# A change to a kernel

A Trainium2 kernel in Tile for eight cores. Each change is traced through the code before it is run; then its result is given, and at the end why.

## The inputs

From the reference program:

~~~python
kernel_name = 'mk_xattn_ffn_d1_seqx_r8_776fa1'
_drawn_inputs = setup_float32
def setup_float32(seed: int=0):
    np.random.seed(seed)
    _w = jnp.asarray
    def _rec_inputs():
        import jax
        import jax.numpy as jnp
        _rk = jax.random.key(0)
        x = 7.22e-05 + 1 * jax.random.normal(jax.random.fold_in(_rk, 1), (16, 128, 256), jnp.float32)
        _lenS = 128 - jax.random.randint(jax.random.fold_in(_rk, 7), (16,), 0, max(1, 128 // 4) + 1, jnp.int32)
        _lenS2 = 128 - jax.random.randint(jax.random.fold_in(_rk, 8), (16,), 0, max(1, 128 // 4) + 1, jnp.int32)
        _ctx_512P = jax.random.normal(jax.random.fold_in(_rk, 11), (16, 16, 64), jnp.float32)
        _ctx_512c = jax.random.dirichlet(jax.random.fold_in(_rk, 511), 0.3 * jnp.ones((16,), jnp.float32), (16, 128))
        _ctx_512t = jnp.einsum('bsk,bkd->bsd', _ctx_512c, _ctx_512P)
        _ctx_512t = _ctx_512t * jax.lax.rsqrt(jnp.mean(jnp.square(_ctx_512t)) + 1e-12) * 0.953939
        ctx_512 = -0.000514642 + 1.00011 * (_ctx_512t + 0.3 * jax.random.normal(jax.random.fold_in(_rk, 611), (16, 128, 64), jnp.float32))
        return (x, ctx_512)
    x, ctx_512 = _rec_inputs()
    def _L0_xattn_setup():
        import jax, jax.numpy as jnp
        import numpy as np
        import math
        NUM_Q_HEADS = 32
        NUM_KV_HEADS = 8
        key = jax.random.key(0)
        k1, k2, k3 = jax.random.split(key, 3)
        B, S, E = (2, 256, 256)
        kv_E = NUM_KV_HEADS * (E // NUM_Q_HEADS)
        q = jax.random.normal(k1, (B, S, E), dtype=jnp.float32)
        k = jax.random.normal(k2, (B, S, kv_E), dtype=jnp.float32)
        v = jax.random.normal(k3, (B, S, kv_E), dtype=jnp.float32)
        return {'q': q, 'k': k, 'v': v}
    _L0_xattn_all = _L0_xattn_setup()
    _L0_xattn_in = {k: v for k, v in _L0_xattn_all.items() if k in ()}
    del _L0_xattn_all
    def _L0_ffn_setup():
        import jax, jax.numpy as jnp
        import numpy as np
        NUM_ACT = 2
        key = jax.random.key(0)
        k1, k2, k3, k4, k5 = jax.random.split(key, 5)
        B, S, D, I, E = (4, 64, 256, 512, 8)
        x = jax.random.normal(k1, (B, S, D), dtype=jnp.float32)
        gate_w = jax.random.normal(k2, (E, D), dtype=jnp.float32) * 0.02
        w1 = jax.random.normal(k3, (E, I, D), dtype=jnp.float32) * 0.02
        w2 = jax.random.normal(k4, (E, D, I), dtype=jnp.float32) * 0.02
        w3 = jax.random.normal(k5, (E, I, D), dtype=jnp.float32) * 0.02
        return {'x': x, 'gate_w': gate_w, 'w1': w1, 'w2': w2, 'w3': w3}
    _L0_ffn_all = _L0_ffn_setup()
    _L0_ffn_in = {k: v for k, v in _L0_ffn_all.items() if k in ('gate_w', 'w1', 'w2', 'w3')}
    del _L0_ffn_all
    return {'x': x, 'ctx_512': ctx_512, 'L0_ffn_gate_w': _L0_ffn_in['gate_w'], 'L0_ffn_w1': _L0_ffn_in['w1'], 'L0_ffn_w2': _L0_ffn_in['w2'], 'L0_ffn_w3': _L0_ffn_in['w3']}
def setup_float32(seed=0):
    import zlib
    import numpy as np
    out = dict(_drawn_inputs(seed))
    spreads = {}
    factors = {'L0_ffn_gate_w': 5.254, 'L0_ffn_w1': 4.615, 'L0_ffn_w2': 4.568, 'L0_ffn_w3': 4.567}
    for name, (base, spread) in spreads.items():
        noise = np.random.default_rng([zlib.crc32(name.encode()), seed]).standard_normal(out[name].shape)
        drawn = base * np.exp(spread * noise) if base else spread * noise
        out[name] = jnp.asarray(drawn.astype(out[name].dtype))
    for name, factor in factors.items():
        out[name] = (out[name] * factor).astype(out[name].dtype)
    return out
def setup_inputs():
    return {k: jnp.asarray(v).astype(jnp.bfloat16) for k, v in setup_float32(0).items()}
~~~

## The kernel

This version passes the check below.

~~~python
import numpy as np
import ml_dtypes
from concourse import bass, mybir
AF = mybir.ActivationFunctionType
OP = mybir.AluOpType
AX = mybir.AxisListType
F32 = mybir.dt.float32
F16 = mybir.dt.float16
I32 = mybir.dt.int32
BF = mybir.dt.bfloat16
PSUM = bass.MemoryType.PSUM
R8 = ("core_a", "core_b", "hbm")
SCALE = float(1.0 / np.sqrt(8.0))
K2MAX = 198.0
def input_shard_spec():
    return {
        "x": (R8, None, None),
        "ctx_512": (R8, None, None),
        "L0_ffn_w1": (R8, None, None),
        "L0_ffn_w2": (R8, None, None),
        "L0_ffn_w3": (R8, None, None),
    }
def slow_path(tc, S):
    nc = tc.nc
    V, A, T, G = nc.vector, nc.scalar, nc.tensor, nc.gpsimd
    xs, cs, idf, gT, wall = S["xs"], S["cs"], S["idf"], S["gT"], S["wall"]
    with tc.tile_pool(name="sl", bufs=1) as sl, tc.tile_pool(name="sps", bufs=1, space=PSUM) as sp:
        q = sl.tile([128, 2, 256], F32, name="sq")
        kf = sl.tile([128, 2, 64], F32, name="skf")
        o = sl.tile([128, 2, 256], F32, name="so")
        mv = sl.tile([128, 2, 2], F32, name="smv")
        st = sl.tile([128, 6], F32, name="sst")
        r = sl.tile([128, 2], F32, name="sr")
        x1 = sl.tile([128, 2, 256], F32, name="sx1")
        xT = sl.tile([128, 2, 2, 128], BF, name="sxT")
        xT32 = sl.tile([128, 2, 2, 128], F32, name="sxT32")
        gt = sl.tile([128, 2, 8], F32, name="sgt")
        def ln(dst, src):
            for b in range(2):
                V.bn_stats(st[:], src[:, b, :])
                V.bn_aggr(mv[:, b, :], st[:])
            V.tensor_scalar(r[:], mv[:, :, 1], 1e-5, None, OP.add)
            for b in range(2):
                G.tensor_tensor(r[:, b:b + 1], r[:, b:b + 1], S["mh"], OP.pow)
            for b in range(2):
                V.tensor_scalar(dst[:, b, :], src[:, b, :], mv[:, b, 0:1], r[:, b:b + 1], OP.subtract, OP.mult)
        ln(q, xs)
        V.tensor_copy(kf[:], cs[:])
        qt = sl.tile([8, 5, 128], F32, name="sqt")
        mx = sl.tile([128, 4], F32, name="smx")
        pe = sl.tile([128, 4, 128], F32, name="spe")
        pt = sl.tile([128, 4, 128], F32, name="spt")
        sm = sl.tile([128, 4], F32, name="ssm")
        xk = sl.tile([128, 40], F32, name="sxk")
        ov = sl.tile([128, 32], F32, name="sov")
        ps5 = sp.tile([8, 4, 128], F32, name="sps5")
        ps6 = sp.tile([8, 128], F32, name="sps6")
        pss = sp.tile([128, 4, 128], F32, name="spss")
        pso = sp.tile([128, 4, 8], F32, name="spso")
        for b in range(2):
            with tc.For_i(0, 8, 1) as kh:
                V.tensor_copy(xk[:, 0:32], q[:, b, bass.ds(kh * 32, 32)])
                V.tensor_copy(xk[:, 32:40], kf[:, b, bass.ds(kh * 8, 8)])
                for g in range(4):
                    T.transpose(ps5[:, g, :], xk[:, g * 8:g * 8 + 8], idf)
                T.transpose(ps6[:], xk[:, 32:40], idf)
                V.tensor_copy(qt[:, 0:4, :], ps5[:])
                V.tensor_copy(qt[:, 4, :], ps6[:])
                for g in range(4):
                    T.matmul(pss[:, g, :], qt[:, g, :], qt[:, 4, :], start=True, stop=True)
                V.reduce_max(mx[:], pss[:], axis=AX.X)
                V.tensor_tensor(pe[:], pss[:], mx[:].unsqueeze(2).to_broadcast([128, 4, 128]), OP.subtract)
                A.activation(pe[:], pe[:], AF.Exp, scale=SCALE)
                V.reduce_sum(sm[:], pe[:], axis=AX.X)
                V.reciprocal(sm[:], sm[:])
                for g in range(4):
                    T.transpose(pss[:, g, :], pe[:, g, :], idf)
                V.tensor_copy(pt[:], pss[:])
                for g in range(4):
                    T.matmul(pso[:, g, :], pt[:, g, :], xk[:, 32:40], start=True, stop=True)
                V.tensor_tensor(ov[:].rearrange("p (g d) -> p g d", d=8), pso[:],
                                sm[:].unsqueeze(2).to_broadcast([128, 4, 8]), OP.mult)
                V.tensor_copy(o[:, b, bass.ds(kh * 32, 32)], ov[:])
        V.tensor_tensor(x1[:], o[:], xs[:], OP.add)
        ln(q, x1)
        tp = sp.tile([128, 2, 128], F32, name="stp")
        lg = sp.tile([128, 8], F32, name="slg")
        m8 = sl.tile([128, 8], F32, name="sm8")
        ex = sl.tile([128, 8], F32, name="sex")
        dn = sl.tile([128, 1], F32, name="sdn")
        for b in range(2):
            for k in range(2):
                T.transpose(tp[:, k, :], q[:, b, k * 128:(k + 1) * 128], idf)
            V.tensor_copy(xT32[:, :, b, :], tp[:])
            V.tensor_copy(xT[:, :, b, :], tp[:])
            for k in range(2):
                T.matmul(lg[:], xT32[:, k, b, :], gT[:, k, :], start=(k == 0), stop=(k == 1))
            V.max(m8[:], lg[:])
            V.tensor_scalar(ex[:], lg[:], m8[:, 0:1], None, OP.subtract)
            A.activation(ex[:], ex[:], AF.Exp)
            V.scalar_tensor_tensor(gt[:, b, :], lg[:], m8[:, 1:2], ex[:], OP.is_ge, OP.mult)
            V.reduce_sum(dn[:], gt[:, b, :], axis=AX.X)
            V.reciprocal(dn[:], dn[:])
            V.tensor_scalar(gt[:, b, :], gt[:, b, :], dn[:], None, OP.mult)
        we = sl.tile([128, 4, 768], BF, name="swe")
        ge = sl.tile([128, 2], F32, name="sge")
        s1 = sl.tile([128, 256], BF, name="ss1")
        hT = sl.tile([128, 4, 256], BF, name="shT")
        h13 = sp.tile([128, 2, 256], F32, name="sh13")
        yp = sp.tile([128, 2, 256], F32, name="syp")
        with tc.For_i(0, 8, 1) as e:
            for c in range(4):
                V.tensor_copy(we[:, c, :], wall[c][:, bass.ds(e, 1), :].rearrange("p o f -> p (o f)"))
            V.tensor_copy(ge[:], gt[:, :, bass.ds(e, 1)].rearrange("p b o -> p (b o)"))
            for c in range(4):
                for j in range(2):
                    for k in range(2):
                        T.matmul(h13[:, j, :], we[:, c, (j * 2 + k) * 128:(j * 2 + k + 1) * 128],
                                 xT[:, k].rearrange("p b t -> p (b t)"), start=(k == 0), stop=(k == 1))
                A.activation(s1[:], h13[:, 0, :], AF.Silu)
                V.tensor_tensor(hT[:, c, :], h13[:, 1, :], s1[:], OP.mult)
            for b in range(2):
                for c in range(4):
                    T.matmul(yp[:, b, :], hT[:, c, b * 128:(b + 1) * 128], we[:, c, 512:768], start=(c == 0), stop=(c == 3))
                V.scalar_tensor_tensor(x1[:, b, :], yp[:, b, :], ge[:, b:b + 1], x1[:, b, :], OP.mult, OP.add)
        for b in range(2):
            V.tensor_copy(S["ob"][b][:], x1[:, b, :])
def kernel(tc, ins, outs):
    nc = tc.nc
    x, ctx, gate = ins["x"], ins["ctx_512"], ins["L0_ffn_gate_w"]
    w1, w2, w3 = ins["L0_ffn_w1"], ins["L0_ffn_w2"], ins["L0_ffn_w3"]
    out = outs[0]
    V, A, T, G = nc.vector, nc.scalar, nc.tensor, nc.gpsimd
    ET = mybir.EngineType
    eye = np.eye(128, dtype=np.float32)
    up = np.triu(np.ones((128, 128), np.float32))
    one = np.ones((128, 128), np.float32)
    iot = np.tile(np.arange(1, 129, dtype=np.float32)[None], (128, 1))
    gm = np.zeros((128, 4), np.float32)
    for p in range(128):
        gm[p, (p // 8) % 4] = 1.0
    ca_d = nc.inline_tensor(eye.astype(np.float16), name="c_a")
    cs_d = nc.inline_tensor(np.concatenate([gm, np.full((128, 1), -0.5, np.float32), np.full((128, 1), np.e, np.float32), eye[:, 0:8]], 1).copy(), name="c_s")
    cb_d = nc.inline_tensor(np.concatenate([eye, up, one, iot], 1).astype(ml_dtypes.bfloat16), name="c_b")
    cf_d = nc.inline_tensor(eye.copy(), name="c_f")
    with tc.tile_pool(name="sb", bufs=1) as sb, tc.tile_pool(name="wk", bufs=2) as wk:
        cs = sb.tile([128, 2, 64], BF, name="cs")
        nc.scalar.dma_start(out=cs[:], in_=ctx.rearrange("b p d -> p b d"))
        xs = sb.tile([128, 2, 256], BF, name="xs")
        nc.sync.dma_start(out=xs[:], in_=x.rearrange("b p d -> p b d"))
        cm4 = sb.tile([128, 14], F32, name="cm4")
        nc.scalar.dma_start(out=cm4[:], in_=cs_d[:])
        idh = sb.tile([128, 128], F16, name="idh")
        nc.sync.dma_start(out=idh[:], in_=ca_d[:])
        gw = sb.tile([8, 256], BF, name="gw")
        nc.sync.dma_start(out=gw[:], in_=gate[:, :])
        w1n = sb.tile([128, 4, 256], BF, name="w1n")
        w3n = sb.tile([128, 4, 256], BF, name="w3n")
        w2n = sb.tile([128, 2, 512], BF, name="w2n")
        cb = sb.tile([128, 512], BF, name="cb")
        cf = sb.tile([128, 128], F32, name="cf")
        nc.sync.dma_start(out=cb[:], in_=cb_d[:])
        nc.gpsimd.dma_start(out=w1n[:], in_=w1.rearrange("e (c p) d -> p (e c) d", p=128))
        nc.sync.dma_start(out=w3n[:], in_=w3.rearrange("e (c p) d -> p (e c) d", p=128))
        nc.gpsimd.dma_start(out=w2n[:], in_=w2.rearrange("e (c p) i -> p (e c) i", p=128))
        nc.sync.dma_start(out=cf[:], in_=cf_d[:])
        idb, upt, ones, iota = cb[:, 0:128], cb[:, 128:256], cb[:, 256:384], cb[:, 384:512]
        idf, mh, ebase, id8 = cf[:], cm4[:, 4:5], cm4[:, 5:6], cm4[0:8, 6:14]
        wmine = [sb.tile([128, 768], BF, name=f"wmine{c}") for c in range(4)]
        wall = [sb.tile([128, 8, 768], BF, name=f"wall{c}") for c in range(4)]
        qT = [sb.tile([128, 2, 128], F16, name=f"qT{b}") for b in range(2)]
        kpad = [[sb.tile([128, 4, 128], F16, name=f"kpad{b}{h}") for h in range(2)] for b in range(2)]
        va = sb.tile([128, 2, 8, 9], BF, name="va")
        gT = sb.tile([128, 2, 8], F32, name="gT")
        x1 = sb.tile([128, 2, 256], F32, name="x1")
        xn = [sb.tile([128, 256], BF, name=f"xn{b}") for b in range(2)]
        mk = [sb.tile([128, 8], BF, name=f"mk{b}") for b in range(2)]
        gb = [sb.tile([128, 8], BF, name=f"gb{b}") for b in range(2)]
        P = [sb.tile([128, 8, 128], BF, name=f"P{b}") for b in range(2)]
        ST = [sb.tile([128, 8, 128], BF, name=f"ST{b}") for b in range(2)]
        xg = [sb.tile([128, 2, 512], BF, name=f"xg{h}") for h in range(2)]
        gsl = sb.tile([128, 8], F32, name="gsl")
        ob = [sb.tile([128, 256], BF, name=f"ob{b}") for b in range(2)]
        flag = sb.tile([128, 1], F32, name="flag")
        flags = sb.tile([128, 8, 1], F32, name="flags")
        redo = sb.tile([1, 1], I32, name="redo")
        warm = sb.tile([128, 512], BF, name="warm")
        lgh = [sb.tile([128, 8], F32, name=f"lgh{b}") for b in range(2)]
        m8 = [sb.tile([128, 8], F32, name=f"m8{b}") for b in range(2)]
        r2 = [sb.tile([128, 1], F32, name=f"r2{b}") for b in range(2)]
        mv2 = [sb.tile([128, 2], F32, name=f"mv2{b}") for b in range(2)]
        st2 = [sb.tile([128, 2, 6], F32, name=f"st2{b}") for b in range(2)]
        kmx = sb.tile([1, 1], F32, name="kmx")
        V.memset(warm[:], 0.0)
        G.memset(va[:], 1.0)
        G.memset(flag[:], 0.0)
        ged = [sb.tile([128, 1], F32, name=f"ged{b}") for b in range(2)]
        def gates_a(b):
            d = wk.tile([128, 1], F32, name="gd")
            V.tensor_scalar(d[:], m8[b][:, 1:2], m8[b][:, 0:1], r2[b][:], OP.subtract, OP.mult)
            G.tensor_tensor(ged[b][:], ebase, d[:], OP.pow)
        def gates_b(b):
            g1 = wk.tile([128, 1], F32, name="gg1")
            g2 = wk.tile([128, 1], F32, name="gg2")
            t = wk.tile([128, 8], F32, name="gt")
            V.tensor_scalar(g1[:], ged[b][:], 1.0, None, OP.add)
            V.reciprocal(g1[:], g1[:])
            V.tensor_tensor(g2[:], ged[b][:], g1[:], OP.mult)
            V.tensor_tensor(g1[:], g1[:], g2[:], OP.subtract)
            V.tensor_scalar(t[:], lgh[b][:], m8[b][:, 0:1], g1[:], OP.is_ge, OP.mult)
            V.scalar_tensor_tensor(gb[b][:], mk[b][:], g2[:], t[:], OP.mult, OP.add)
        with tc.tile_pool(name="ps_tr", bufs=1, space=PSUM) as ptr, \
             tc.tile_pool(name="ps_sc", bufs=2, space=PSUM) as psc, \
             tc.tile_pool(name="ps_av", bufs=2, space=PSUM) as pav, \
             tc.collective(replica_groups=[list(range(8))], shared_outs=[w[:] for w in wall], sems=4) as cc, \
             tc.manual_schedule(engines={ET.PE, ET.Activation, ET.DVE, ET.Pool}):
            sm = ptr.tile([128, 512], F32, name="sm")
            nc.scalar.preload_act_table(AF.Exp)
            def dummy(n, dst, w=240, o=144):
                for _ in range(n):
                    T.matmul(dst[:, o:o + w], warm[:, 0:128], warm[:, 0:w], start=True, stop=True)
            dummy(7, sm, 512, 0)
            def w_tr(c):
                tp = ptr.tile([128, 768], BF, name="tr")
                for wi, wn in ((0, w1n), (1, w3n)):
                    for k in range(2):
                        T.transpose(tp[:, (wi * 2 + k) * 128:(wi * 2 + k + 1) * 128], wn[:, c, k * 128:(k + 1) * 128], idb)
                for k in range(2):
                    T.transpose(tp[:, 512 + k * 128:640 + k * 128], w2n[:, k, c * 128:(c + 1) * 128], idb)
                return tp
            def w_send(c, tp, eng):
                (A.copy if eng is A else V.tensor_copy)(wmine[c][:], tp[:])
                return cc.remote_dma_broadcast_einops(wall[c][:], wmine[c][:], remote_sem=cc.sems[c], repeat="R p f -> S p R f")
            csr = cs[:].rearrange("p b (k d) -> p b k d", d=8)
            kd = [wk.tile([128, 8, 4, 8], F16, name="kd") for b in range(2)]
            mv = [wk.tile([128, 2], F32, name="mv") for b in range(2)]
            rs1 = [wk.tile([128, 1], F32, name="rs1") for b in range(2)]
            kps, qps = {}, {}
            def kdup(b):
                V.tensor_copy(kd[b][:], csr[:, b].unsqueeze(2).to_broadcast([128, 8, 4, 8]))
            def ktr(b):
                for hf in range(2):
                    kps[b, hf] = pav.tile([128, 128], F16, name="ops")
                    T.transpose(kps[b, hf][:], kd[b][:, hf * 4:(hf + 1) * 4, :, :].rearrange("p k s d -> p (k s d)"), idh[:])
            def kmul(b, hf, gs, act=False):
                for g in gs:
                    if act:
                        A.activation(kpad[b][hf][:, g], kps[b, hf][:], AF.Copy, scale=cm4[:, g:g + 1])
                    else:
                        V.tensor_scalar(kpad[b][hf][:, g], kps[b, hf][:], cm4[:, g:g + 1], None, OP.mult)
            def qtr(b, pool, nm, copy):
                qps = pool.tile([128, 2, 128], F16, name=nm)
                for hf in range(2):
                    T.transpose(qps[:, hf, :], q[b][:, hf * 128:(hf + 1) * 128], idh[:])
                copy(qT[b][:], qps[:])
            scs, pts, opss = {}, {}, {}
            def qk(i):
                b, hf, rp = i // 4, (i // 2) % 2, i % 2
                sc = scs[i] = psc.tile([128, 2, 512], F32, name="sc")
                for g in range(4):
                    for rr in range(2):
                        r = rp * 2 + rr
                        T.matmul(sc[:, rr, g * 128:(g + 1) * 128],
                                 kpad[b][hf][32 * r:32 * r + 32, g, :],
                                 qT[b][32 * r:32 * r + 32, hf, :],
                                 start=True, stop=True, tile_position=(32 * r, 0))
            def ex(i):
                pts[i] = wk.tile([128, 2, 512], BF, name="pT", bufs=4)
                A.activation(pts[i][:], scs[i][:], AF.Exp, scale=SCALE)
            def new_ops(h):
                if h not in opss:
                    opss[h] = pav.tile([128, 512], F32, name="ops")
                return opss[h]
            def o9(h):
                return opss[h][:, 0:144].rearrange("p (h d) -> p h d", d=9)
            def av(i):
                b, hf, rp = i // 4, (i // 2) % 2, i % 2
                new_ops(i // 2)
                ops = o9(i // 2)
                for rr in range(2):
                    kh = rp * 2 + rr
                    for g in range(4):
                        T.matmul(ops[:, kh * 4 + g, :], pts[i][:, rr, g * 128:(g + 1) * 128], va[:, b, hf * 4 + kh, :], start=True, stop=True)
            xts = {}
            def half_ops(h):
                b, hf = h // 2, h % 2
                ops = o9(h)
                rs = wk.tile([128, 16], F32, name="rs")
                o = wk.tile([128, 16, 8], F32, name="o")
                xh = x1[:, b, hf * 128:(hf + 1) * 128]
                return [
                    lambda: V.reciprocal(rs[:], ops[:, 0:16, 8]),
                    lambda: V.tensor_tensor(o[:], ops[:, 0:16, 0:8], rs[:].unsqueeze(2).to_broadcast([128, 16, 8]), OP.mult),
                    lambda: V.tensor_tensor(xh, o[:].rearrange("p h d -> p (h d)"), xs[:, b, hf * 128:(hf + 1) * 128], OP.add),
                    lambda: V.bn_stats(st2[b][:, hf, :], xh),
                ]
            def half_a(h):
                for f in half_ops(h):
                    f()
            def half_t(h, copy):
                b, hf = h // 2, h % 2
                xps = sm[:, 0:128]
                T.transpose(xps, x1[:, b, hf * 128:(hf + 1) * 128], idf)
                xts[h] = wk.tile([128, 128], F32, name="xT")
                copy(xts[h][:], xps)
            def half_l(h):
                T.matmul(sm[:, 384 + 8 * h:392 + 8 * h], xts[h][:], gT[:, h % 2, :], start=True, stop=True)
            def half_s(h):
                b, hf = h // 2, h % 2
                lg = sm[:, 384 + 8 * h:392 + 8 * h]
                if hf == 0:
                    V.tensor_copy(lgh[b][:], lg)
                else:
                    V.tensor_tensor(lgh[b][:], lgh[b][:], lg, OP.add)
            ve2s, nmr = {}, {}
            def ln2_a(b):
                V.bn_aggr(mv2[b][:], st2[b][:].rearrange("p h s -> p (h s)"))
            def ln2_b(b):
                ve2s[b] = wk.tile([128, 1], F32, name="ve2")
                V.tensor_scalar(ve2s[b][:], mv2[b][:, 1:2], 1e-5, None, OP.add)
                G.tensor_tensor(r2[b][:], ve2s[b][:], mh, OP.pow)
            def xnorm_a(b):
                nmr[b] = wk.tile([128, 1], F32, name="nmr")
                V.tensor_scalar(nmr[b][:], mv2[b][:, 0:1], -1.0, r2[b][:], OP.mult, OP.mult)
            def xnorm_b(b):
                A.activation(xn[b][:], x1[:, b, :], AF.Identity, scale=r2[b][:], bias=nmr[b][:])
            def top2_a(b):
                V.max(m8[b][:], lgh[b][:])
            def top2_b(b):
                V.tensor_scalar(mk[b][:], lgh[b][:], m8[b][:, 1:2], None, OP.is_ge)
            pos = {}
            def cums(b):
                cums_a(b)
                cums_b(b)
            def cums_b(b):
                cps = sm[:, 416 + 8 * b:424 + 8 * b]
                pos[b] = wk.tile([128, 8], BF, name="pos")
                V.tensor_tensor(pos[b][:], cps, mk[b][:], OP.mult)
            def cums_a(b):
                cps = sm[:, 416 + 8 * b:424 + 8 * b]
                if b:
                    T.matmul(cps, ones, mk[0][:], start=True, stop=False)
                T.matmul(cps, upt, mk[b][:], start=(b == 0), stop=True)
            def hot(b, e0, e1, eng=V):
                n = e1 - e0
                eng.tensor_tensor(P[b][:, e0:e1, :], iota.unsqueeze(1).to_broadcast([128, n, 128]),
                                pos[b][:, e0:e1].unsqueeze(2).to_broadcast([128, n, 128]), OP.is_equal)
            def gather(hf, gx, bs):
                for k in range(2):
                    for b in bs:
                        T.matmul(gx[:, k, :], xn[b][:, k * 128:(k + 1) * 128],
                                 P[b][:, hf * 4:(hf + 1) * 4, :].rearrange("p e s -> p (e s)"), start=(b == 0), stop=(b == 1))
            st = [wk.tile([128, 6], F32, name="st") for b in range(2)]
            ve = [wk.tile([128, 1], F32, name="ve") for b in range(2)]
            q = [wk.tile([128, 256], F16, name="q") for b in range(2)]
            V.bn_stats(st[0][:], xs[:, 0, :])
            V.bn_aggr(mv[0][:], st[0][:])
            V.tensor_scalar(ve[0][:], mv[0][:, 1:2], 1e-5, None, OP.add)
            G.tensor_tensor(rs1[0][:], ve[0][:], mh, OP.pow)
            kdup(0)
            kdup(1)
            ktr(0)
            dummy(2, sm)
            V.bn_stats(st[1][:], xs[:, 1, :])
            kmul(0, 1, range(2), act=True)
            V.tensor_scalar(q[0][:], xs[:, 0, :], mv[0][:, 0:1], rs1[0][:], OP.subtract, OP.mult)
            kmul(0, 0, range(4))
            qtr(0, ptr, "tr", A.copy)
            dummy(2, sm)
            kmul(0, 1, range(2, 4), act=True)
            V.bn_aggr(mv[1][:], st[1][:])
            V.tensor_scalar(ve[1][:], mv[1][:, 1:2], 1e-5, None, OP.add)
            G.tensor_tensor(rs1[1][:], ve[1][:], mh, OP.pow)
            gmn = wk.tile([8, 1], F32, name="gmn")
            gwc = wk.tile([8, 256], F32, name="gwc")
            qk(0)
            ex(0)
            qk(1)
            ex(1)
            ktr(1)
            dummy(4, sm)
            kmul(1, 0, range(4))
            V.tensor_scalar(q[1][:], xs[:, 1, :], mv[1][:, 0:1], rs1[1][:], OP.subtract, OP.mult)
            kmul(1, 1, range(4))
            G.tensor_copy(va[:, :, :, 0:8], csr)
            qtr(1, pav, "ops", V.tensor_copy)
            V.reduce_sum(gmn[:], gw[:], axis=AX.X)
            ks = wk.tile([128, 128], F32, name="ks")
            G.tensor_scalar(gmn[:], gmn[:], 1.0 / 256, None, OP.mult)
            G.tensor_scalar(gwc[:], gw[:], gmn[:], None, OP.subtract)
            G.tensor_tensor(ks[:], cs[:].rearrange("p b f -> p (b f)"), cs[:].rearrange("p b f -> p (b f)"), OP.mult)
            qk(2)
            ex(2)
            av(0)
            dummy(4, opss[0])
            tp0 = w_tr(0)
            inc = w_send(0, tp0, V)
            qk(3)
            ex(3)
            av(1)
            dummy(2, new_ops(1))
            half_a(0)
            for k in range(2):
                T.transpose(sm[:, 432 + 8 * k:440 + 8 * k], gwc[:, k * 128:(k + 1) * 128], id8)
            V.tensor_copy(gT[:].rearrange("p k e -> p (k e)"), sm[:, 432:448])
            qk(4)
            ex(4)
            av(2)
            dummy(4, opss[1])
            qk(5)
            ex(5)
            av(3)
            half_t(0, V.tensor_copy)
            tp1 = w_tr(1)
            half_a(1)
            qk(6)
            ex(6)
            av(4)
            half_l(0)
            dummy(3, opss[2])
            half_s(0)
            w_send(1, tp1, V)
            half_t(1, V.tensor_copy)
            qk(7)
            ex(7)
            av(5)
            half_l(1)
            dummy(2, new_ops(3))
            f = half_ops(2)
            f[0]()
            half_s(1)
            f[1]()
            top2_a(0)
            f[2]()
            top2_b(0)
            f[3]()
            ln2_a(0)
            av(6)
            dummy(3, opss[3])
            av(7)
            cums_a(0)
            half_t(2, V.tensor_copy)
            ln2_b(0)
            gx = {(0, k): psc.tile([128, 512], F32, name="sc") for k in range(2)}
            gx.update({(1, k): pav.tile([128, 512], F32, name="ops") for k in range(1)})
            tp2 = w_tr(2)
            f = half_ops(3)
            f[0]()
            cums_b(0)
            f[1]()
            f[2]()
            xnorm_a(0)
            f[3]()
            w_send(2, tp2, A)
            half_l(2)
            dummy(2, gx[0, 0])
            half_t(3, A.copy)
            xnorm_b(0)
            ln2_a(1)
            half_s(2)
            ln2_b(1)
            dummy(3, gx[0, 0])
            hot(0, 0, 4)
            xnorm_a(1)
            xnorm_b(1)
            half_l(3)
            half_s(3)
            top2_a(1)
            top2_b(1)
            nc.scalar.preload_act_table(AF.Silu)
            dummy(2, gx[0, 0])
            tp3 = w_tr(3)
            cums(1)
            hot(1, 0, 4)
            hot(0, 4, 8)
            hot(1, 4, 8)
            w_send(3, tp3, A)
            gx[1, 1] = pav.tile([128, 512], F32, name="ops")
            def gather(hf, b):
                for k in range(2):
                    T.matmul(gx[hf, k][:], xn[b][:, k * 128:(k + 1) * 128],
                             P[b][:, hf * 4:(hf + 1) * 4, :].rearrange("p e s -> p (e s)"), start=(b == 0), stop=(b == 1))
            gather(0, 0)
            dummy(2, sm)
            gather(0, 1)
            gather(1, 0)
            gather(1, 1)
            for hf in range(2):
                A.copy(xg[hf][:, 0, :], gx[hf, 0][:])
                V.tensor_copy(xg[hf][:, 1, :], gx[hf, 1][:])
            gates_a(0)
            gates_a(1)
            for c in range(4):
                cc.wait_inc(cc.sems[c], inc, acquire=[wall[c][:]])
        with tc.tile_pool(name="ps_h", bufs=4, space=PSUM) as ph, \
             tc.tile_pool(name="ps_y", bufs=1, space=PSUM) as py, \
             tc.manual_schedule(engines={ET.PE, ET.Activation, ET.DVE, ET.Pool}):
            ypt = [py.tile([128, 2, 256], F32, name=f"y{i}") for i in range(4)]
            def up_unit(c, hf):
                h1 = ph.tile([128, 4, 128], F32, name="h")
                h3 = ph.tile([128, 4, 128], F32, name="h")
                for j in range(4):
                    e = hf * 4 + j
                    for hh, o0 in ((h1, 0), (h3, 256)):
                        for k in range(2):
                            T.matmul(hh[:, j, :], wall[c][:, e, o0 + k * 128:o0 + (k + 1) * 128],
                                     xg[hf][:, k, j * 128:(j + 1) * 128], start=(k == 0), stop=(k == 1))
                s1 = wk.tile([128, 4, 128], BF, name="s1")
                A.activation(s1[:], h1[:], AF.Silu)
                hT = wk.tile([128, 4, 128], BF, name="hT")
                V.tensor_tensor(hT[:], h3[:], s1[:], OP.mult)
                return c, hf, hT
            def down_unit(c, hf, hT):
                for j in range(4):
                    e = hf * 4 + j
                    T.matmul(ypt[e // 2][:, e % 2, :], hT[:, j, :], wall[c][:, e, 512:768],
                             start=(c == 0 and e % 2 == 0), stop=(c == 3 and e % 2 == 1))
            prev = None
            for c in range(4):
                for hf in range(2):
                    cur = up_unit(c, hf)
                    if prev:
                        down_unit(*prev)
                    prev = cur
                    if c == 0 and hf == 1:
                        gates_b(0)
                        gates_b(1)
                if c == 2:
                    for b in range(2):
                        tp = ph.tile([128, 8, 128], BF, name="h")
                        for e in range(8):
                            T.transpose(tp[:, e, :], P[b][:, e, :], idb)
                        V.tensor_copy(ST[b][:], tp[:])
                    gsp = ph.tile([128, 8], F32, name="h")
                    for e in range(8):
                        for b in range(2):
                            T.matmul(gsp[:, e:e + 1], P[b][:, e, :], gb[b][:, e:e + 1], start=(b == 0), stop=(b == 1))
                    V.tensor_copy(gsl[:], gsp[:])
                    cnt = ph.tile([128, 8], F32, name="h")
                    for b in range(2):
                        T.matmul(cnt[:], ones, mk[b][:], start=(b == 0), stop=(b == 1))
                    kr = wk.tile([128, 16], F32, name="kr")
                    km = wk.tile([128, 1], F32, name="km")
                    V.reduce_sum(kr[:], ks[:].rearrange("p (k d) -> p k d", d=8), axis=AX.X)
                    V.reduce_max(km[:], kr[:], axis=AX.X)
                    cm = wk.tile([1, 1], F32, name="cm")
                    V.reduce_max(cm[:], cnt[0:1, :], axis=AX.X)
                    V.tensor_scalar(cm[:], cm[:], 128.5, None, OP.is_gt)
                    kp = ph.tile([1, 128], F32, name="h")
                    T.transpose(kp[:], km[:], idf)
                    V.reduce_max(kmx[:], kp[:], axis=AX.X)
                    V.scalar_tensor_tensor(flag[0:1, :], kmx[:], K2MAX, cm[:], OP.is_gt, OP.add)
            down_unit(*prev)
            ysb = [sb.tile([128, 256], BF, name=f"ysb{e}") for e in range(8)]
            for e in range(8):
                if e // 2 % 2:
                    V.tensor_scalar(ysb[e][:], ypt[e // 2][:, e % 2, :], gsl[:, e:e + 1], None, OP.mult)
                else:
                    A.activation(ysb[e][:], ypt[e // 2][:, e % 2, :], AF.Copy, scale=gsl[:, e:e + 1])
            fin = [ph.tile([128, 256], F32, name="h") for b in range(2)]
            every = [sb.tile([128, 8, 256], BF, name=f"every{b}") for b in range(2)]
            for hf in range(2):
                for b in range(2):
                    for e in range(hf * 4, hf * 4 + 4):
                        T.matmul(fin[b][:], ST[b][:, e, :], ysb[e][:], start=(e == 0), stop=(e == 7))
            ov = out.rearrange("(r b) p d -> p r b d", b=2)
            def publish(src, fl=False):
                with tc.collective(replica_groups=[list(range(8))], shared_outs=[t[:] for t in every] + [flags[:]] * fl, sems=2 + fl) as cc:
                    if fl:
                        incf = cc.remote_dma_broadcast_einops(flags[:], flag[:], remote_sem=cc.sems[2], repeat="R p f -> S p R f")
                    for b in range(2):
                        src(b)
                        inc = cc.remote_dma_broadcast_einops(every[b][:], ob[b][:], remote_sem=cc.sems[b], repeat="R p f -> S p R f")
                    for b in range(2):
                        cc.wait_inc(cc.sems[b], inc, acquire=[every[b][:]])
                    if fl:
                        cc.wait_inc(cc.sems[2], incf, acquire=[flags[:]])
                nc.sync.dma_start(out=ov[:, :, 0, :], in_=every[0][:])
                nc.scalar.dma_start(out=ov[:, :, 1, :], in_=every[1][:])
            publish(lambda b: V.tensor_tensor(ob[b][:], fin[b][:], x1[:, b, :], OP.add), True)
            V.reduce_max(redo[:], flags[0:1, :, 0], axis=AX.X)
        slow = nc.values_load(redo[:], min_val=0, max_val=2)
        with tc.If(slow != 0):
            slow_path(tc, dict(xs=xs, cs=cs, idf=idf, mh=mh, gT=gT, wall=wall, ob=ob))
            publish(lambda b: None)
~~~

## The check

Each version is built for the chip and then run in the instruction-level simulator with its race detector on. The run must end, and the outputs must be finite and agree with the reference within bounds. A version can fail by a data race, a semaphore race, a deadlock, NaN or inf, wrong values, a read of memory that it has not written, or a refusal by the build. The simulator fills memory that was never written with NaN and refuses most reads of bytes that still belong to an earlier tile. Tile gives a tile its slot at its first write; tiles of one tag take their slots in the order in which the code first writes them, while other ready work may be reordered; a deadlock over slots is found when the kernel is built. The race detector takes semaphore waits and drains, with what follows from them, as order. Queue order serves between TensorE's matmuls and transposes, except in the row-tile case below; on another engine it does not order a compute instruction's write after an earlier compute instruction's read, whatever the distance. It also counts as data races, when nothing orders them, two engines on one PSUM bank and 32-partition quadrant, reads included; two matmuls from different row tiles of one tiling mode into one bank and quadrant; and two Pool instructions in which different Q7 cores both read or both write the same 16 partitions, the cores being counted from each operand's start partition. A wait on an engine's compute instruction covers its earlier compute instructions. Most reads of SBUF or PSUM bytes last written under another tensor's name are refused, padding included.

## Change 1, to the kernel above

~~~diff
--- before.py
+++ after.py
@@ -184,6 +184,8 @@
         flag = sb.tile([128, 1], F32, name="flag")
         flags = sb.tile([128, 8, 1], F32, name="flags")
         redo = sb.tile([1, 1], I32, name="redo")
+        cnti = sb.tile([1, 8], I32, name="cnti")
+        cntf = sb.tile([1, 8], F32, name="cntf")
         warm = sb.tile([128, 512], BF, name="warm")
         lgh = [sb.tile([128, 8], F32, name=f"lgh{b}") for b in range(2)]
         m8 = [sb.tile([128, 8], F32, name=f"m8{b}") for b in range(2)]
@@ -194,21 +196,23 @@
         V.memset(warm[:], 0.0)
         G.memset(va[:], 1.0)
         G.memset(flag[:], 0.0)
-        ged = [sb.tile([128, 1], F32, name=f"ged{b}") for b in range(2)]
+        ged = sb.tile([128, 2], F32, name="ged")
         def gates_a(b):
             d = wk.tile([128, 1], F32, name="gd")
             V.tensor_scalar(d[:], m8[b][:, 1:2], m8[b][:, 0:1], r2[b][:], OP.subtract, OP.mult)
-            G.tensor_tensor(ged[b][:], ebase, d[:], OP.pow)
-        def gates_b(b):
-            g1 = wk.tile([128, 1], F32, name="gg1")
-            g2 = wk.tile([128, 1], F32, name="gg2")
-            t = wk.tile([128, 8], F32, name="gt")
-            V.tensor_scalar(g1[:], ged[b][:], 1.0, None, OP.add)
+            G.tensor_tensor(ged[:, b:b + 1], ebase, d[:], OP.pow)
+        def gates_b():
+            g1 = wk.tile([128, 2], F32, name="gg1")
+            g2 = wk.tile([128, 2], F32, name="gg2")
+            t = [wk.tile([128, 8], F32, name="gt") for b in range(2)]
+            V.tensor_scalar(g1[:], ged[:], 1.0, None, OP.add)
             V.reciprocal(g1[:], g1[:])
-            V.tensor_tensor(g2[:], ged[b][:], g1[:], OP.mult)
+            V.tensor_tensor(g2[:], ged[:], g1[:], OP.mult)
             V.tensor_tensor(g1[:], g1[:], g2[:], OP.subtract)
-            V.tensor_scalar(t[:], lgh[b][:], m8[b][:, 0:1], g1[:], OP.is_ge, OP.mult)
-            V.scalar_tensor_tensor(gb[b][:], mk[b][:], g2[:], t[:], OP.mult, OP.add)
+            for b in range(2):
+                V.tensor_scalar(t[b][:], lgh[b][:], m8[b][:, 0:1], g1[:, b:b + 1], OP.is_ge, OP.mult)
+            for b in range(2):
+                V.scalar_tensor_tensor(gb[b][:], mk[b][:], g2[:, b:b + 1], t[b][:], OP.mult, OP.add)
         with tc.tile_pool(name="ps_tr", bufs=1, space=PSUM) as ptr, \
              tc.tile_pool(name="ps_sc", bufs=2, space=PSUM) as psc, \
              tc.tile_pool(name="ps_av", bufs=2, space=PSUM) as pav, \
@@ -470,10 +474,13 @@
             nc.scalar.preload_act_table(AF.Silu)
             dummy(2, gx[0, 0])
             tp3 = w_tr(3)
-            cums(1)
+            cums_a(1)
+            for b in range(2):
+                T.matmul(sm[:, 448:456], ones, mk[b][:], start=(b == 0), stop=(b == 1))
+            cums_b(1)
             hot(1, 0, 4)
-            hot(0, 4, 8)
-            hot(1, 4, 8)
+            V.tensor_copy(cntf[:], sm[0:1, 448:456])
+            V.tensor_scalar(cnti[:], cntf[:], 1.0, 128.0, OP.max, OP.min)
             w_send(3, tp3, A)
             gx[1, 1] = pav.tile([128, 512], F32, name="ops")
             def gather(hf, b):
@@ -483,28 +490,35 @@
             gather(0, 0)
             dummy(2, sm)
             gather(0, 1)
+            gates_a(0)
+            gates_a(1)
+            A.copy(xg[0][:, 0, :], gx[0, 0][:])
+            V.tensor_copy(xg[0][:, 1, :], gx[0, 1][:])
+            hot(0, 4, 8)
+            hot(1, 4, 8)
             gather(1, 0)
             gather(1, 1)
-            for hf in range(2):
-                A.copy(xg[hf][:, 0, :], gx[hf, 0][:])
-                V.tensor_copy(xg[hf][:, 1, :], gx[hf, 1][:])
-            gates_a(0)
-            gates_a(1)
+            A.copy(xg[1][:, 0, :], gx[1, 0][:])
+            V.tensor_copy(xg[1][:, 1, :], gx[1, 1][:])
             for c in range(4):
                 cc.wait_inc(cc.sems[c], inc, acquire=[wall[c][:]])
-        with tc.tile_pool(name="ps_h", bufs=4, space=PSUM) as ph, \
+        with tc.tile_pool(name="ps_h", bufs=1, space=PSUM) as ph, \
              tc.tile_pool(name="ps_y", bufs=1, space=PSUM) as py, \
              tc.manual_schedule(engines={ET.PE, ET.Activation, ET.DVE, ET.Pool}):
             ypt = [py.tile([128, 2, 256], F32, name=f"y{i}") for i in range(4)]
+            nreg = []
+            h1s = [ph.tile([128, 4, 128], F32, name=f"h1{i}") for i in range(2)]
+            h3s = [ph.tile([128, 4, 128], F32, name=f"h3{i}") for i in range(2)]
             def up_unit(c, hf):
-                h1 = ph.tile([128, 4, 128], F32, name="h")
-                h3 = ph.tile([128, 4, 128], F32, name="h")
+                h1, h3 = h1s[hf], h3s[hf]
                 for j in range(4):
                     e = hf * 4 + j
                     for hh, o0 in ((h1, 0), (h3, 256)):
                         for k in range(2):
-                            T.matmul(hh[:, j, :], wall[c][:, e, o0 + k * 128:o0 + (k + 1) * 128],
-                                     xg[hf][:, k, j * 128:(j + 1) * 128], start=(k == 0), stop=(k == 1))
+                            o_ap, x_ap = hh[:, j, :], xg[hf][:, k, j * 128:(j + 1) * 128]
+                            if c:
+                                o_ap, x_ap = o_ap.shape_from_register(nreg[e]), x_ap.shape_from_register(nreg[e])
+                            T.matmul(o_ap, wall[c][:, e, o0 + k * 128:o0 + (k + 1) * 128], x_ap, start=(k == 0), stop=(k == 1))
                 s1 = wk.tile([128, 4, 128], BF, name="s1")
                 A.activation(s1[:], h1[:], AF.Silu)
                 hT = wk.tile([128, 4, 128], BF, name="hT")
@@ -519,36 +533,39 @@
             for c in range(4):
                 for hf in range(2):
                     cur = up_unit(c, hf)
+                    if c == 0 and hf == 1:
+                        _, vals = nc.values_load_multi_w_load_instructions(
+                            cnti[:], engines=[ET.PE], min_val=1, max_val=128,
+                            skip_runtime_bounds_check_because="DVE clamps the counts to 1..128")
+                        for e in range(8):
+                            nreg.append(T.shape_register(e))
+                            T.move_shape([nreg[e]], [[(1, vals[e])]])
+                        for b in range(2):
+                            tp = ypt[2 + b][:].rearrange("p e d -> p (e d)").bitcast(BF).rearrange("p (e t) -> p e t", e=8)
+                            for e in range(8):
+                                T.transpose(tp[:, e, :], P[b][:, e, :], idb)
+                            A.copy(ST[b][:], tp)
                     if prev:
                         down_unit(*prev)
                     prev = cur
                     if c == 0 and hf == 1:
-                        gates_b(0)
-                        gates_b(1)
+                        gates_b()
                 if c == 2:
-                    for b in range(2):
-                        tp = ph.tile([128, 8, 128], BF, name="h")
-                        for e in range(8):
-                            T.transpose(tp[:, e, :], P[b][:, e, :], idb)
-                        V.tensor_copy(ST[b][:], tp[:])
-                    gsp = ph.tile([128, 8], F32, name="h")
+                    gsp = h1s[0][:, 3, 120:128]
                     for e in range(8):
                         for b in range(2):
                             T.matmul(gsp[:, e:e + 1], P[b][:, e, :], gb[b][:, e:e + 1], start=(b == 0), stop=(b == 1))
-                    V.tensor_copy(gsl[:], gsp[:])
-                    cnt = ph.tile([128, 8], F32, name="h")
-                    for b in range(2):
-                        T.matmul(cnt[:], ones, mk[b][:], start=(b == 0), stop=(b == 1))
+                    V.tensor_copy(gsl[:], gsp)
                     kr = wk.tile([128, 16], F32, name="kr")
                     km = wk.tile([128, 1], F32, name="km")
                     V.reduce_sum(kr[:], ks[:].rearrange("p (k d) -> p k d", d=8), axis=AX.X)
+                    cm = wk.tile([1, 1], F32, name="cm")
+                    V.reduce_max(cm[:], cntf[:], axis=AX.X)
                     V.reduce_max(km[:], kr[:], axis=AX.X)
-                    cm = wk.tile([1, 1], F32, name="cm")
-                    V.reduce_max(cm[:], cnt[0:1, :], axis=AX.X)
                     V.tensor_scalar(cm[:], cm[:], 128.5, None, OP.is_gt)
-                    kp = ph.tile([1, 128], F32, name="h")
-                    T.transpose(kp[:], km[:], idf)
-                    V.reduce_max(kmx[:], kp[:], axis=AX.X)
+                    kp = h1s[0][0:1, 2, :]
+                    T.transpose(kp, km[:], idf)
+                    V.reduce_max(kmx[:], kp, axis=AX.X)
                     V.scalar_tensor_tensor(flag[0:1, :], kmx[:], K2MAX, cm[:], OP.is_gt, OP.add)
             down_unit(*prev)
             ysb = [sb.tile([128, 256], BF, name=f"ysb{e}") for e in range(8)]
@@ -557,12 +574,12 @@
                     V.tensor_scalar(ysb[e][:], ypt[e // 2][:, e % 2, :], gsl[:, e:e + 1], None, OP.mult)
                 else:
                     A.activation(ysb[e][:], ypt[e // 2][:, e % 2, :], AF.Copy, scale=gsl[:, e:e + 1])
-            fin = [ph.tile([128, 256], F32, name="h") for b in range(2)]
+            fin = [h3s[b][:].rearrange("p e s -> p (e s)")[:, 0:256] for b in range(2)]
             every = [sb.tile([128, 8, 256], BF, name=f"every{b}") for b in range(2)]
             for hf in range(2):
                 for b in range(2):
                     for e in range(hf * 4, hf * 4 + 4):
-                        T.matmul(fin[b][:], ST[b][:, e, :], ysb[e][:], start=(e == 0), stop=(e == 7))
+                        T.matmul(fin[b], ST[b][:, e, :], ysb[e][:], start=(e == 0), stop=(e == 7))
             ov = out.rearrange("(r b) p d -> p r b d", b=2)
             def publish(src, fl=False):
                 with tc.collective(replica_groups=[list(range(8))], shared_outs=[t[:] for t in every] + [flags[:]] * fl, sems=2 + fl) as cc:
@@ -577,7 +594,7 @@
                         cc.wait_inc(cc.sems[2], incf, acquire=[flags[:]])
                 nc.sync.dma_start(out=ov[:, :, 0, :], in_=every[0][:])
                 nc.scalar.dma_start(out=ov[:, :, 1, :], in_=every[1][:])
-            publish(lambda b: V.tensor_tensor(ob[b][:], fin[b][:], x1[:, b, :], OP.add), True)
+            publish(lambda b: V.tensor_tensor(ob[b][:], fin[b], x1[:, b, :], OP.add), True)
             V.reduce_max(redo[:], flags[0:1, :, 0], axis=AX.X)
         slow = nc.values_load(redo[:], min_val=0, max_val=2)
         with tc.If(slow != 0):
~~~

### Trace

**1. The diff in order.**
- New SBUF tiles `cnti` [1,8] I32 and `cntf` [1,8] F32.
- `ged` becomes one [128,2] tile. `gates_b` handles both batches, with `t` a list of two tiles of tag "gt".
- `cums(1)` is split, and a count matmul into `sm[:, 448:456]` goes between its halves. `cntf` and `cnti` follow.
- `hot(.,4,8)`, the `xg` copies and `gates_a` move.
- `ps_h` goes from 4 rotating slots to named `h1s[2]`, `h3s[2]`, bufs=1.
- For c>0 the up matmuls take register shapes.
- The ST transposes go through `ypt[2]` and `ypt[3]`, copied by A.
- `gsp` and `kp` become views of `h1s[0]`. The old `cnt` matmul is gone. `fin` becomes views of `h3s`.

**2. Space.** "h10", "h11", "h30" and "h31" are [128,4,128] F32, 2048 bytes each, so four banks. `ypt` takes four more, 8 of 8. No further tile of `ph` remains: `tp`, `gsp`, `cnt`, `kp` and `fin` all lost their `ph.tile` calls. SBUF grows by tens of bytes per partition.

**3. Does the count disturb sm?** The prefix sum is `T.matmul(cps, ones, mk[0][:], start=True, stop=False)`, then `upt, mk[1]` with stop, at columns 424:432. The count comes after that group ends, at 448:456. Its start clears the bank's written bits but not its data, as the Trainium skill's PSUM page states, so `cums_b(1)` still reads the right 424:432. The gT transposes used 432:448 and were copied out long before. The later `dummy(2, sm)` covers 144:384. PE writes and V reads of `sm` share one bank within one tensor, which Tile serializes. No overlap of columns or of time remains.

**4. Are the counts right?** b=0 starts and b=1 accumulates, so every row holds the token total per expert. `mk` is 0/1 in bf16, summed in fp32: exact. `cntf` takes partition 0. `V.tensor_scalar(cnti[:], cntf[:], 1.0, 128.0, OP.max, OP.min)` gives an integer within 1..128. The overflow flag reads the unclamped `cntf`, so a count of 129 or more still gives `is_gt` 128.5 and the slow path. `reduce_max` [1,8] to [1,1] is legal on V.

**5. The moved hot and gather.** V order: `cums_b(1)`, `hot(1,0,4)`, `cntf`, `cnti`, two gate subtractions, the copy of `gx[0,1]`, `hot(0,4,8)`, `hot(1,4,8)`, the copy of `gx[1,1]`. PE order: count, tile 0 of `gather`, dummies, `gather(0,1)`, then `gather(1,0)`, which needs `hot(0,4,8)`. The V copy before that hot needs `gather(0,1)`, earlier on PE and dependent on `hot(0,0,4)` and `hot(1,0,4)`, both earlier on V. No cycle there. `gx[1,0]` and `gx[1,1]` are first written in `gather(1,0)`, in that order, into slots whose old `ops` readers (`half_ops(2)` and `half_ops(3)`) were issued earlier on V.

**6. Gates.** Pool writes `ged[:, 0:1]` and `ged[:, 1:2]`, both from partition 0, so each Q7 core keeps its own partitions. V reads the full `ged` only after both. Tags gg1 and gg2 have one tile each; gt has two tiles for two slots, both written before either is read last, and two slots hold them. The scalars `g1[:, b:b + 1]` and `g2[:, b:b + 1]` are [128,1] F32. Formula unchanged.

**7. Registers.** At c=0, hf=1, after `up_unit(0,1)`, PE loads eight values from `cnti` and moves (1, n) into `nreg[e]`. The first use is `up_unit(1,0)`, later on PE; at c=0 `if c:` skips the empty list. The writer of `cnti` is V in the first block, which does not wait on this PE code. Step 1 is right for the F32 output and the bf16 moving operand, each a 128-wide contiguous run. Whether the builder accepts `shape_from_register` on a matmul, the printed lines do not show, and the Trainium skill does not say.

**8. What do the short matmuls leave unwritten?** Take expert 0 with n=60. At c=0 all 128 columns of `h1s[0][:,0,:]` are written. `P` is zero beyond slot 60, since `pos` never equals a higher iota, so `xg` and these columns are 0. At c=1 columns 0..59 are restarted by k=0 and accumulated by k=1 on bits just set. Columns 60..127 keep zeros, and the Silu reads written memory of the same tile. j=1's start clears bits of j=0, whose k=1 is already issued. h3 is in its own bank.

At c=2's end `gsp` puts gates into expert 3's columns 120:128 and `kp` puts norms into row 0 of expert 2. At c=3, columns below n are overwritten; those above hold finite leftovers. h3's columns above n are still 0, because `gsp` and `kp` touch only h1. So hT there is silu(finite)·0 = 0, and `gsl` is zero for empty slots as well. An expert with count 0 uses n=1 with a zero column. The suspicion dies on `V.tensor_tensor(hT[:], h3[:], s1[:], OP.mult)`.

**9. ypt as scratch.** Eight 128-column bf16 transposes fill 2048 bytes, exactly one bank, with even contiguous pairs. A reads them into ST. The next `down_unit` is (0,0), which writes `ypt[0]` and `ypt[1]`. `down_unit(0,1)`, in the c=1 trip, is the first into `ypt[2]` and `ypt[3]`: e=4 has start=True, clearing the whole bank's bits; e=5 without start finds them clear and overwrites. Same for 6 and 7. The write waits for A's copy through the tile dependency. `P[b]` is full by then.

**10. gsp, kp, fin.** `gsp` follows `up_unit(2,1)`; the Silu of (2,0) is the previous reader of `h1s[0]` and is tracked. V copies `gsl`, then the fp32 transpose writes `kp` in the same bank: same tensor, so serialized across engines. `up_unit(3,0)` waits for V's `kmx`. `fin[0]` and `fin[1]` lie in `h3s[0]` and `h3s[1]`, different banks, so interleaved groups do not clear each other. Their last readers, the hT multiplies of c=3, feed the down matmuls before. Each fin matmul group covers all 256 columns that `publish` reads.

**11. Slots of hT and s1.** Two each. `up_unit(1,0)` writes a third hT after `down_unit(0,0)` has been issued, and the inserted transposes and register loads wait on nothing behind them. PE meets A's copy only at `down_unit(0,1)`, and A's copy needs only earlier transposes. The chain advances.

**12. Weighing.** No fault was found. The riskiest access is the full-width read of `h1s` after short writes, closed by the full c=0 write and by h3's zeros in the same slots. The second risk is the builder's treatment of register shapes on matmul, left open by the printed lines. A pass is expected; a build refusal would be the next likeliest.

Verdict before the run: it passes the check (chance of passing: 77 in 100).

### Result

The version passed the check.

## Why change 1 passed

A near version read memory that it had not written, or went out of bounds:

~~~text
concourse.bass_interp.WorkerFailure: Worker process crashed during simulation: 2 (exit code 1), 3 (exit code 1), 4 (exit code 1), 6 (exit code 1), 7 (exit code 1)
Worker 2 raised RuntimeError: Attempt to read data for psum tensor h_711 (id: 36) accessed memory that's potentially conflicting with
- h_610 (line 511, id: 32)
(The other workers' errors are in this exception's `raised`, and on stderr.)
~~~

From that version to this one (the hunks that bear on the fault; 3 others are left out):

~~~diff
--- before.py
+++ after.py
@@ -503,12 +503,13 @@
             for c in range(4):
                 cc.wait_inc(cc.sems[c], inc, acquire=[wall[c][:]])
-        with tc.tile_pool(name="ps_h", bufs=4, space=PSUM) as ph, \
+        with tc.tile_pool(name="ps_h", bufs=1, space=PSUM) as ph, \
              tc.tile_pool(name="ps_y", bufs=1, space=PSUM) as py, \
              tc.manual_schedule(engines={ET.PE, ET.Activation, ET.DVE, ET.Pool}):
             ypt = [py.tile([128, 2, 256], F32, name=f"y{i}") for i in range(4)]
             nreg = []
+            h1s = [ph.tile([128, 4, 128], F32, name=f"h1{i}") for i in range(2)]
+            h3s = [ph.tile([128, 4, 128], F32, name=f"h3{i}") for i in range(2)]
             def up_unit(c, hf):
-                h1 = ph.tile([128, 4, 128], F32, name="h")
-                h3 = ph.tile([128, 4, 128], F32, name="h")
+                h1, h3 = h1s[hf], h3s[hf]
                 for j in range(4):
                     e = hf * 4 + j
@@ -545,15 +551,10 @@
                     if c == 0 and hf == 1:
                         gates_b()
-                    if c == 1:
-                        tp = ph.tile([128, 8, 128], BF, name="h")
-                        for e in range(8):
-                            T.transpose(tp[:, e, :], P[hf][:, e, :], idb)
-                        A.copy(ST[hf][:], tp[:])
                 if c == 2:
-                    gsp = ph.tile([128, 8], F32, name="h")
+                    gsp = h1s[0][:, 3, 120:128]
                     for e in range(8):
                         for b in range(2):
                             T.matmul(gsp[:, e:e + 1], P[b][:, e, :], gb[b][:, e:e + 1], start=(b == 0), stop=(b == 1))
-                    V.tensor_copy(gsl[:], gsp[:])
+                    V.tensor_copy(gsl[:], gsp)
                     kr = wk.tile([128, 16], F32, name="kr")
                     km = wk.tile([128, 1], F32, name="km")
@@ -563,7 +564,7 @@
                     V.reduce_max(km[:], kr[:], axis=AX.X)
                     V.tensor_scalar(cm[:], cm[:], 128.5, None, OP.is_gt)
-                    kp = ph.tile([1, 128], F32, name="h")
-                    T.transpose(kp[:], km[:], idf)
-                    V.reduce_max(kmx[:], kp[:], axis=AX.X)
+                    kp = h1s[0][0:1, 2, :]
+                    T.transpose(kp, km[:], idf)
+                    V.reduce_max(kmx[:], kp, axis=AX.X)
                     V.scalar_tensor_tensor(flag[0:1, :], kmx[:], K2MAX, cm[:], OP.is_gt, OP.add)
             down_unit(*prev)
~~~

The weak place is the full-width read after a narrowed write. For `c` above 0 each expert's up matmuls write only `nreg[e]` columns, while `A.activation(s1[:], h1[:], AF.Silu)` and the multiply by `h3` read all 512 columns. `h1, h3 = h1s[hf], h3s[hf]` keeps this right: at `c = 0` the shape is unshortened, so all 128 columns of each expert are written under the same tile's name, and later trips overwrite a prefix. What lies past the count in `h3` is the zero product of empty `P` slots, so stale finite values in `h1` are multiplied by 0. That covers the `gsp` and `kp` leftovers in `h1s[0]`.

The near version took two new tiles of tag "h", `h1` and `h3`, from four rotating slots for each unit. A shortened matmul then left the tail of the slot under an earlier tile's name. Its message reports a read of `h_711` that conflicts with `h_610`, and line 511, counted from the first hunk's header, is that version's `h1 = ph.tile([128, 4, 128], F32, name="h")`. It does not name the reading instruction, but the Silu and the multiply by `h3` are the only reads of a tile of tag "h" that are wider than its writes, so the read is one of those two. The kernel before change 1 rotated the same tag safely because its up matmuls filled every column.

The deciding rule is the check's: most reads of bytes last written under another tensor's name are refused, as this one was. It appears in the message.

The trace in hindsight. Step 8 decided it: the full `c = 0` write, the shortened later writes into the same tile, and the zeros in `h3` past the count. Recounted, `gsp` lands in expert 3's columns 120 to 127 and `kp` in row 0 of expert 2, both only in `h1s[0]`, as it says.

Step 7 rested on an unseen point, whether the builder takes `shape_from_register` on a matmul; the pass settles that for the build and the simulator, not for a chip (not run). Step 11's slot argument and step 9's scratch use of `ypt` are borne out by the clean build and run.

To carry over. When a matmul's width becomes a runtime count but its reader keeps the full width, check that the very same tile was once written in full, and that what stays past the count is harmless to the result.
